# A change to a kernel

A Trainium2 kernel in raw Bass. Each change is traced through the code before it is run; then its result is given, and at the end why.

## The inputs

From the reference program:

~~~python
kernel_name = 'mk_seq_preln_d2_jaxref_r8_393f93'
~~~

The reference program's inputs, by name, type and shape:

~~~text
L0_attn_x: float32 [16, 512, 128]
L0_attn_w_dw: float32 [128, 3]
L0_attn_w_pw: float32 [128, 128]
L0_attn_w_qkv: float32 [384, 128]
L0_attn_w_o: float32 [128, 128]
L0_attn_w_gate: float32 [128, 128]
L0_attn_b_gate: float32 [128]
L0_attn_ln_g: float32 [128]
L0_attn_ln_b: float32 [128]
L0_attn_w_moe_gate: float32 [4, 128]
L0_attn_w1: float32 [4, 512, 128]
L0_attn_b1: float32 [4, 512]
L0_attn_w2: float32 [4, 128, 512]
L0_attn_b2: float32 [4, 128]
L0_ffn_gate_w: float32 [8, 128]
L0_ffn_expert_w1: float32 [8, 128, 256]
L0_ffn_expert_w2: float32 [8, 256, 128]
L0_ffn_ln_gamma: float32 [128]
L0_ffn_ln_beta: float32 [128]
L1_attn_Wq: float32 [128, 128]
L1_attn_Wk: float32 [128, 128]
L1_attn_Wv: float32 [128, 128]
L1_ffn_wr: float32 [128, 8]
L1_ffn_br: float32 [8]
L1_ffn_w1: float32 [8, 128, 512]
L1_ffn_b1: float32 [8, 512]
L1_ffn_w2: float32 [8, 512, 128]
L1_ffn_b2: float32 [8, 128]
~~~

## The kernel

This version passes the check below. Parts that the changes do not touch are left out, as marked.

~~~python
from contextlib import ExitStack
from dataclasses import dataclass
import numpy as np
import concourse.bass as bass
from concourse import mybir
F32 = mybir.dt.float32
F32R = mybir.dt.float32r
BF16 = mybir.dt.bfloat16
I32 = mybir.dt.int32
U32 = mybir.dt.uint32
ALU = mybir.AluOpType
ACT = mybir.ActivationFunctionType
AX = mybir.AxisListType
P = 128
# ... lines 15 to 22 left out
EXPERTS = 8
# ... lines 24 to 27 left out
SLOT = 256
REGION = TOKENS + SLOT
NSLOT = 40
DEPTH = 8
SPARE = (NSLOT - TOKENS // SLOT) * SLOT
# ... lines 33 to 55 left out
def _const_columns():
    at = 0
    for name, n in [("ident", P), ("cos", SEQ), ("sin", SEQ), ("tri", P), ("block", P),
                    ("heads", HEADS), ("sel", MOE * P), ("before", P), ("ids", TILES), ("iota", EXPERTS),
                    ("region", EXPERTS), ("slots", NSLOT)]:
# ... lines 61 to 64 left out
def program(nc, x, wsmall, consts, w1t, w2t, wr0, wr1, out):
    rows_dram = [nc.dram_tensor(f"rows{i}", (ROWS, ROW[i]), F32, kind="Internal").ap() for i in range(2)]
    mid_dram = nc.dram_tensor("mid", (NSLOT * SLOT, P), F32, kind="Internal").ap()
    with ExitStack() as ctx:
        def sb(name, shape, dt=F32):
            return ctx.enter_context(nc.sbuf_tensor(name, shape, dt))
# ... lines 71 to 73 left out
        before = sb("before", [P, P], BF16)
# ... lines 75 to 78 left out
        slot_row = sb("slot_row", [P, NSLOT], I32)
        slot_expert = sb("slot_expert", [P, NSLOT], I32)
# ... lines 81 to 90 left out
        scattered = [[ctx.enter_context(nc.semaphore(f"scattered{layer}_{u}")) for u in range(1 + layer)] for layer in range(2)]
        stored = [[ctx.enter_context(nc.semaphore(f"stored{layer}_{u}")) for u in range(DEPTH)] for layer in range(2)]
        shared = dict(nc=nc, X=X, w=w, c=c, PS=PS, before=before, ones=ones,
                      minus_half=minus_half, eps=eps, scratch=scratch)
        slots = dict(slot_row=slot_row, slot_expert=slot_expert, where=where)
# ... lines 96 to 102 left out
        with ExitStack() as sems:
            routed(0, sems=sems, rows=rows_dram[0], weights=wr0, dest=mid_dram, stored=stored[0], **slots, **shared)
            softmax_attention(sems=sems, mid=mid_dram, rows=rows_dram[1], scattered=scattered[1], **slots, **shared)
            routed(1, sems=sems, rows=rows_dram[1], weights=wr1, dest=out, stored=stored[1], **slots, **shared)
# ... lines 107 to 111 left out
def after_previous(eng, sem, b, per=1):
    if not (isinstance(b, int) and b == 0):
# ... lines 114 to 117 left out
def setup(nc, sems, wsmall, consts, W, C, X, w, c, PS, before, ones, minus_half, eps, scratch):
    with ExitStack() as ctx:
# ... lines 120 to 123 left out
        def _(sp):
            sp.dma_start(W[:, :], wsmall).then_inc(weights_in, 16)
            sp.dma_start(C[:, :], consts).then_inc(consts_in, 16)
            sp.wait_ge(weights_in, 16)
            sp.wait_ge(consts_in, 16)
# ... lines 129 to 135 left out
            nc.vector.tensor_copy(before[:, :], c("before"))
# ... lines 137 to 139 left out
def attention_front(nc, sems, X, w, c, PS, before, ones, minus_half, eps, scratch, H, LG, x):
    with ExitStack() as ctx:
        def sb(name, shape, dt=F32):
            return ctx.enter_context(nc.sbuf_tensor(name, shape, dt))
        def sem(name):
            return sems.enter_context(nc.semaphore("a_" + name))
# ... lines 146 to 206 left out
        def diagonal(t, u, tile):
            base = t[:, u, tile, 0, 0:1]
            ap = [list(base.ap[0]), [P + HD, 4], [4 * HD, 4], [1, HD]]
            return bass.AP(tensor=base.tensor, offset=base.offset, ap=ap)
        def tokens(t, b):
            return t[:, bass.ds(b * CT, CT), :]
        def since(b, n):
            return not isinstance(b, int) or b >= n
# ... lines 215 to 227 left out
        def _(sp):
            def load(b):
                after_previous(sp, x_in, b, 16)
                src = x[bass.ds(b, 1), :, :].rearrange("o (c p) d -> p (o c) d", p=P)
                sp.dma_start(X[:, bass.ds(b * CT, CT), :], src).then_inc(x_in, 16)
            def stack(b, u):
                for which, (src, dst, signal) in enumerate([(qphi, qr, q_stacked), (kphi, kr, k_stacked)]):
                    sp.wait_ge(phi_ready, 2 * b + which + 1)
                    for j in range(4):
                        sp.dma_start(dst[32 * j:32 * j + HD, u, :, :], src[32 * j:32 * j + 32, u, :]).then_inc(signal, 16)
            def steps(b, u, n, f, c_):
                if n is not None:
                    load(n)
                if f is not None:
                    stack(f, 1 - u)
            stages(sp, steps)
            sp.wait_ge(x_in, 16 * BATCHES)
# ... lines 245 to 300 left out
        def _(pe):
# ... lines 302 to 313 left out
            def project(b, u, name, n):
                pe.wait_ge(x1_ready, b + 1)
                after_previous(pe, qk_read, b, 2)
                if since(b, 2):
# ... lines 318 to 458 left out
        def _(act):
# ... lines 460 to 466 left out
            def normalise(b):
                act.wait_ge(shift1_ready, b + 1)
                after_previous(act, xnT_psum, b)
                for t in range(CT):
                    xt = X[:, bass.ds(b * CT + t, 1), :].rearrange("p o d -> p (o d)")
                    ins = nc.scalar.activation(xn[:, t, :], xt, ACT.Identity, bias=shift[:, t:t + 1], scale=rstd[:, t:t + 1])
                ins.then_inc(xn_ready, 1)
            def copy_x1(b, u):
                act.wait_ge(pw_psum, b + 1)
                if since(b, 2):
# ... lines 477 to 487 left out
            def copy_v(b, u):
                act.wait_ge(v_psum, b + 1)
                if since(b, 2):
# ... lines 491 to 521 left out
            def scale_h(b):
                act.wait_ge(zT_psum, b + 1)
                nc.scalar.activation(h[:, :], PS[:, 7, :], ACT.Identity, bias=w("ln_b"), scale=w("ln_g")).then_inc(h_ready, 1)
                nc.scalar.activation(H[:, bass.ds(b * SEQ, SEQ)], PS[:, 7, :], ACT.Identity, bias=w("ln_b"),
                                     scale=w("ln_g")).then_inc(H_ready, 1)
            def copy_logits(b):
                act.wait_ge(lg_psum, b + 1)
                nc.scalar.activation(LG[:, bass.ds(b * (CT * MOE), CT * MOE)], PS[:, 7, 0:CT * MOE],
# ... lines 530 to 564 left out
        def _(dve):
            def stats(b):
                dve.wait_ge(x_in, 16 * b + 16)
                after_previous(dve, shift1_ready, b)
                for t in range(CT):
                    xt = X[:, bass.ds(b * CT + t, 1), :].rearrange("p o d -> p (o d)")
# ... lines 571 to 676 left out
def mixture(nc, sems, X, w, c, PS, before, ones, minus_half, eps, scratch, H, LG, w1t, w2t, rows, slot_row, slot_expert, where, scattered):
    with ExitStack() as ctx:
        def sb(name, shape, dt=F32):
            return ctx.enter_context(nc.sbuf_tensor("m_" + name, shape, dt))
        def sem(name):
            return sems.enter_context(nc.semaphore("m_" + name))
# ... lines 683 to 696 left out
        S = sb("S", [P, 3, SEQ])
# ... lines 698 to 711 left out
        routing = Routing(0, ctx, nc, sems, X, w, c, PS, before, ones, minus_half, eps, scratch, rows, slot_row, slot_expert, where,
# ... lines 713 to 726 left out
        def two_before(eng, sem, b, e):
            if e >= 2 or not isinstance(b, int) or b:
                eng.wait_ge(sem, MOE * b + (e - 1))
        def route(step, eng, b):
            if b is not None:
                step(eng, b, 0, b)
# ... lines 733 to 751 left out
        def _(sp):
            sp.dma_start(raw1[:, :], w1t).then_inc(w1_in, 16)
            sp.dma_start(raw2[:, :], w2t).then_inc(w2_in, 16)
            routing.sp_padding(sp)
# ... lines 756 to 765 left out
        def _(pe):
# ... lines 767 to 817 left out
            def one(b, v, p, r):
                for n in range(N):
                    if n == 0:
                        route(routing.pe_count, pe, r)
                    if b is not None:
                        up(b, v, n)
                        if n == 2:
                            if isinstance(b, int) and b == 0:
# ... lines 826 to 874 left out
        def _(dve):
# ... lines 876 to 899 left out
            def split_rows(b, v):
                rows = H[:, bass.ds(b * SEQ, SEQ)]
# ... lines 902 to 912 left out
            def one(b, v, p, r):
                for n in range(N):
# ... lines 915 to 917 left out
                    if n == 7 and p is not None:
                        dve.wait_ge(back_psum, MOE * p + MOE)
                        xb = X[:, bass.ds(p * CT, CT), :]
# ... lines 921 to 923 left out
                    if b is not None:
                        if n == 0:
                            after_previous(dve, gT_psum, b)
                            nc.vector.tensor_copy(gp[:, :].rearrange("p (t e) -> p t e", t=CT),
                                                  gparts[:, bass.ds(b * CT, CT), :]).then_inc(gp_ready, 1)
# ... lines 929 to 937 left out
                    if n == 5 and b is not None and not (isinstance(b, int) and b == BATCHES - 1):
# ... lines 939 to 945 left out
class Routing:
    def __init__(self, layer, ctx, nc, sems, X, w, c, PS, before, ones, minus_half, eps, scratch, rows, slot_row, slot_expert, where,
                 bank, scattered, x_ready):
        self.layer, self.nc, self.X, self.c, self.before, self.ones = layer, nc, X, c, before, ones
        self.minus_half, self.eps, self.scratch, self.rows = minus_half, eps, scratch, rows
        self.slot_row, self.slot_expert, self.where, self.x_ready = slot_row, slot_expert, where, x_ready
        width = ROW[layer]
        self.buffers = buffers = len(scattered)
        self.router = w(f"router{layer}")
        self.bias = w("br1")
        self.bank = PS[:, bank, :]
        def sb(name, shape, dt=F32):
            return ctx.enter_context(nc.sbuf_tensor(f"r{layer}_" + name, shape, dt))
        def sem(name):
            return sems.enter_context(nc.semaphore(f"r{layer}_" + name))
# ... lines 961 to 985 left out
        self.slot_at = sb("slot_at", [P, NSLOT])
        self.number = sb("number", [P, NSLOT])
        self.skipped = sb("skipped", [P, NSLOT])
        self.over = sb("over", [P, EXPERTS, NSLOT])
        self.passed = sb("passed", [P, NSLOT, EXPERTS])
# ... lines 991 to 1016 left out
    def dve_begin(self, dve):
        nc = self.nc
        nc.vector.tensor_copy(self.base[:, :], self.c("region")).then_inc(self.place_step, 1)
        if not self.layer:
            nc.vector.memset(self.where.index[:, :], 0)
        nc.vector.memset(self.row[:, :, :, P:ROW[self.layer]], 0.0).then_inc(self.place_step, 1)
        dve.wait_ge(self.place_step, 2)
    def dve_statistics(self, dve, b, u, turn):
        nc = self.nc
        wait_apart(dve, nc, self.x_ready, b + 1, self.scratch)
        for t in range(CT):
            xt = self.X[:, bass.ds(b * CT + t, 1), :].rearrange("p o d -> p (o d)")
# ... lines 1029 to 1033 left out
    def dve_normalise(self, dve, b, u, turn):
        nc = self.nc
        dve.wait_ge(self.rstd_ready, b + 1)
        if not isinstance(turn, int) or turn:
            dve.wait_ge(self.scattered[u], 16 * CT * turn)
        for t in range(CT):
            xt = self.X[:, bass.ds(b * CT + t, 1), :].rearrange("p o d -> p (o d)")
# ... lines 1041 to 1043 left out
        if self.layer:
            nc.vector.tensor_copy(self.row[:, u, :, COL_ID:COL_ID + 1], self.c("ids")[:, bass.ds(b * CT, CT)].unsqueeze(2))
    def dve_pick(self, dve, b, u, turn):
# ... lines 1047 to 1051 left out
        if self.layer:
# ... lines 1053 to 1064 left out
        if not self.layer:
# ... lines 1066 to 1074 left out
    def dve_gate(self, dve, b, u, turn):
        if self.layer:
# ... lines 1077 to 1089 left out
    def dve_place(self, dve, b, u, turn):
# ... lines 1091 to 1102 left out
        if not self.layer:
            nc.vector.tensor_copy(self.where.row[:, bass.ds(b * CT, CT)], self.pos[:, :])
        nc.vector.tensor_copy(self.posi[:, u, :], self.pos[:, :]).then_inc(self.pos_ready, 1)
    def dve_end(self, dve):
# ... lines 1107 to 1109 left out
        nc.vector.tensor_scalar(self.slot_at[:, :], self.c("slots"), float(SLOT), None, ALU.mult).then_inc(table, 1)
        dve.wait_ge(table, 2)
        by_expert = [P, EXPERTS, NSLOT]
# ... lines 1113 to 1118 left out
        if not self.layer:
            nc.vector.tensor_scalar(self.where.jump[:, :], self.tiles[:, :], -float(SLOT), float(REGION), ALU.mult, ALU.add)
        nc.vector.tensor_scalar(self.jump[:, :], self.tiles[:, :], -float(SLOT), float(REGION), ALU.mult, ALU.add).then_inc(table, 1)
        dve.wait_ge(table, 6)
        by_slot = [P, NSLOT, EXPERTS]
# ... lines 1124 to 1128 left out
        nc.vector.tensor_scalar(self.slot_expert[:, :], self.number[:, :], float(EXPERTS - 1), None, ALU.min).then_inc(table, 1)
# ... lines 1130 to 1136 left out
    def pool_begin(self, pool):
# ... lines 1138 to 1141 left out
        if self.layer:
# ... lines 1143 to 1156 left out
    def pool_scatter(self, pool, b, u, turn):
        nc = self.nc
        if not self.layer:
            pool.wait_ge(self.tv_ready, b + 1)
        pool.wait_ge(self.pos_ready, b + 1)
        if self.layer:
# ... lines 1163 to 1165 left out
        for t in range(CT):
            nc.gpsimd.indirect_dma_start(
                out=self.rows, out_offset=bass.IndirectOffsetOnAxis(ap=self.posi[:, u, t:t + 1], axis=0),
# ... lines 1169 to 1182 left out
        for t in range(CT):
            mm = nc.tensor.matmul(self.bank[:, t * EXPERTS:(t + 1) * EXPERTS], self.xT[:, t * P:(t + 1) * P], self.router,
                                  start=True, stop=True)
        mm.then_inc(self.lg_psum, 1)
    def pe_count(self, pe, b, u, turn):
        nc = self.nc
        pe.wait_ge(self.hot_ready, b + 1)
        flat = self.hot[:, :, :].rearrange("p t e -> p (t e)")
        C0 = CT * EXPERTS
        nc.tensor.matmul(self.bank[:, C0:2 * C0], self.before[:, :], flat, start=True, stop=True, skip_group_check=True)
        for d in range(1, CT):
            nc.tensor.matmul(self.bank[:, C0 + d * EXPERTS:2 * C0], self.ones[:, :], flat[:, 0:(CT - d) * EXPERTS],
                             start=False, stop=True, skip_group_check=True)
        for t in range(CT):
            mm = nc.tensor.matmul(self.bank[:, 2 * C0:2 * C0 + EXPERTS], self.ones[:, :], self.hot[:, t, :],
                                  start=(t == 0), stop=(t == CT - 1))
        mm.then_inc(self.count_psum, 1)
    def act_copy_xT(self, act, b, u, turn):
        nc = self.nc
        act.wait_ge(self.xT_psum, b + 1)
        after_previous(act, self.lg_psum, b)
        nc.scalar.activation(self.xT[:, :], self.bank, ACT.Copy).then_inc(self.xT_ready, 1)
    def act_copy_x(self, act, b, u, turn):
        nc = self.nc
        nc.scalar.activation(self.row[:, u, :, COL_X:COL_X + P], self.X[:, bass.ds(b * CT, CT), :], ACT.Copy).then_inc(self.x_copied, 1)
    def sp_padding(self, sp):
        sp.wait_ge(self.cleared, 1)
        spare = self.rows[EXPERTS * REGION:, :].rearrange("(n p) r -> p n r", p=P)
        for s in range(SPARE // SLOT):
            sp.dma_start(spare[:, 2 * s:2 * s + 2, :], self.padding[:, :, :]).then_inc(self.padded, 16)
        sp.wait_ge(self.ends_ready, 1)
        for e in range(EXPERTS):
            end = sp.value_load(self.padi[0:1, e:e + 1], min_val=e * REGION, max_val=e * REGION + TOKENS)
            sp.dma_start(self.rows[bass.ds(end, SLOT), :].rearrange("(n p) r -> p n r", p=P),
                         self.padding[:, :, :]).then_inc(self.padded, 16)
        sp.wait_ge(self.padded, 16 * (SPARE // SLOT + EXPERTS))
def routed(layer, nc, sems, X, w, c, PS, before, ones, minus_half, eps, scratch, rows, weights, dest, slot_row, slot_expert, where, stored):
    chunks = (2, 4)[layer]
    B1 = 2 * chunks * P
    B2 = B1 + chunks
    with ExitStack() as ctx:
        def sb(name, shape, dt=F32):
            return ctx.enter_context(nc.sbuf_tensor(f"f{layer}_" + name, shape, dt))
        def sem(name):
            return sems.enter_context(nc.semaphore(f"f{layer}_" + name))
        row = sb("row", [P, DEPTH, 2, ROW[layer]])
        wt = sb("wt", [P, DEPTH, weights.shape[2]])
        xT = sb("xT", [P, 2, SLOT])
        hid = sb("hid", [P, 2, chunks, SLOT])
        y = sb("y", [P, 2, 2, P])
        xb = sb("xb", [P, 2, 2, P])
        st = sb("st", [P, 2, 2, 6])
        mv = sb("mv", [P, 2, 2, 2])
        ve = sb("ve", [P, 2, 2])
        rstd = sb("rstd", [P, 2, 2])
        centred = sb("centred", [P, 2, 2, P])
        res = sb("res", [P, DEPTH, 2, P])
        token = sb("token", [P, DEPTH, 2], I32)
        told = sb("told", [P, CT])
        rows_in = [sem(f"rows_in{u}") for u in range(DEPTH)]
        weights_in = [sem(f"weights_in{u}") for u in range(DEPTH)]
        xT_psum = sem("xT_psum"); xT_ready = sem("xT_ready"); h_psum = sem("h_psum")
        hid_ready = sem("hid_ready"); out_psum = sem("out_psum"); y_ready = sem("y_ready"); stats = sem("stats")
        mv_ready = sem("mv_ready"); ve_done = sem("ve_done"); rstd_ready = sem("rstd_ready")
        xb_ready = sem("xb_ready"); centred_ready = sem("centred_ready")
        found = sem("found"); res_ready = sem("res_ready"); told_done = sem("told_done")
        block = ctx.enter_context(nc.Block())
        ident = c("ident")
        def over_slots(eng, step):
            turns = NSLOT // DEPTH
            for s in range(DEPTH):
                step(s, s, 0)
            with eng.Fori(1, turns - 1) as i:
                for u in range(DEPTH):
                    step(i * DEPTH + u, u, i)
            for u in range(DEPTH):
                step(NSLOT - DEPTH + u, u, turns - 1)
        def since(s, n):
            return not isinstance(s, int) or s >= n
        def last(s):
            return isinstance(s, int) and s == NSLOT - 1
        @block.sync
        def _(sp):
            def store(s, u):
                sp.wait_ge(res_ready, s + 1)
                sp.dma_start(dest[bass.ds(s * SLOT, SLOT), :].rearrange("(p a) d -> p a d", a=2), res[:, u, :, :]).then_inc(stored[u], 16)
            def step(s, u, turn):
                if not layer and since(s, DEPTH):
                    store(s - DEPTH if isinstance(s, int) else s + (-DEPTH), u)
                r = sp.value_load(slot_row[0:1, bass.ds(s, 1)], min_val=0, max_val=ROWS - SLOT)
                e = sp.value_load(slot_expert[0:1, bass.ds(s, 1)], min_val=0, max_val=EXPERTS - 1)
                if layer and since(s, DEPTH):
                    sp.wait_ge(res_ready, s - (DEPTH - 1))
                sp.dma_start(row[:, u, :, :], rows[bass.ds(r, SLOT), :].rearrange("(p a) r -> p a r", a=2)).then_inc(rows_in[u], 16)
                sp.dma_start(wt[:, u, :], weights[bass.ds(e, 1), :, :].rearrange("o p n -> (o p) n")).then_inc(weights_in[u], 16)
            over_slots(sp, step)
            if not layer:
                for u in range(DEPTH):
                    store(NSLOT - DEPTH + u, u)
                for u in range(DEPTH):
                    sp.wait_ge(stored[u], 16 * NSLOT // DEPTH)
        @block.gpsimd
        def _(pool):
            def inverse_deviation(s, v):
                pool.wait_ge(mv_ready, s + 1)
                nc.gpsimd.tensor_tensor(ve[:, v, :], mv[:, v, :, 1], eps[:, 0:2], ALU.add).then_inc(ve_done, 1)
                pool.wait_ge(ve_done, s + 1)
                nc.gpsimd.tensor_tensor(rstd[:, v, :], ve[:, v, :], minus_half[:, 0:2], ALU.pow).then_inc(rstd_ready, 1)
            def store(s, u):
                pool.wait_ge(res_ready, s + 1)
                after_previous(pool, told_done, s)
                nc.gpsimd.tensor_tensor(told[:, :], minus_half[:, :], minus_half[:, :], ALU.mult).then_inc(told_done, 1)
                for a in range(2):
                    nc.gpsimd.indirect_dma_start(
                        out=dest, out_offset=bass.IndirectOffsetOnAxis(ap=token[:, u, a:a + 1], axis=0),
                        in_=res[:, u, a, :], in_offset=None, bounds_check=TOKENS - 1, oob_is_err=False).then_inc(stored[u], 16)
            def step(s, u, turn):
                if layer:
                    store(s, u)
                    return
                inverse_deviation(s, u % 2)
            over_slots(pool, step)
            if layer:
                for u in range(DEPTH):
                    pool.wait_ge(stored[u], 32 * NSLOT // DEPTH)
        @block.tensor
        def _(pe):
            def turn_rows(s, u, turn):
                pe.wait_ge(rows_in[u], 16 * (turn + 1))
                for a in range(2):
                    mm = nc.tensor.transpose(PS[:, u % 2, a * P:(a + 1) * P], row[:, u, a, 0:P], ident)
                mm.then_inc(xT_psum, 1)
            def up(s, u, turn):
                pe.wait_ge(weights_in[u], 16 * (turn + 1))
                pe.wait_ge(xT_ready, s + 1)
                for f in range(chunks):
                    bank, half = divmod(f, 2)
                    mm = nc.tensor.matmul(PS[:, 2 + 2 * (u % 2) + bank, half * SLOT:(half + 1) * SLOT],
                                          wt[:, u, f * P:(f + 1) * P], xT[:, u % 2, :], start=True, stop=True)
                mm.then_inc(h_psum, 1)
            def down(s, u):
                pe.wait_ge(hid_ready, s + 1)
                if since(s, 2):
                    pe.wait_ge(res_ready if layer else y_ready, s - 1)
                v = u % 2
                for a in range(2):
                    for f in range(chunks):
                        mm = nc.tensor.matmul(PS[:, 6 + v, a * P:(a + 1) * P], hid[:, v, f, a * P:(a + 1) * P],
                                              wt[:, u, (chunks + f) * P:(chunks + f + 1) * P],
                                              start=(f == 0), stop=(f == chunks - 1))
                mm.then_inc(out_psum, 1)
            turn_rows(0, 0, 0)
            def step(s, u, turn):
                if not last(s):
                    turn_rows(s + 1, (u + 1) % DEPTH, turn + (u + 1) // DEPTH)
                up(s, u, turn)
                if since(s, 1):
                    down(s + (-1), (u - 1) % DEPTH)
            over_slots(pe, step)
            down(NSLOT - 1, DEPTH - 1)
        @block.scalar
        def _(act):
            nc.scalar.preload_act_table(ACT.Gelu)
            def copy_xT(s, v):
                act.wait_ge(xT_psum, s + 1)
                nc.scalar.activation(xT[:, v, :], PS[:, v, 0:SLOT], ACT.Copy).then_inc(xT_ready, 1)
            def gelu(s, u):
                act.wait_ge(h_psum, s + 1)
                if since(s, 2):
                    act.wait_ge(out_psum, s - 1)
                v = u % 2
                if layer:
                    for f in range(chunks):
                        bank, half = divmod(f, 2)
                        ins = nc.scalar.activation(hid[:, v, f, :], PS[:, 2 + 2 * v + bank, half * SLOT:(half + 1) * SLOT],
                                                   ACT.Gelu, bias=wt[:, u, B1 + f:B1 + f + 1])
                else:
                    ins = nc.scalar.activation(hid[:, v, :, :].rearrange("p f t -> p (f t)"), PS[:, 2 + 2 * v, :], ACT.Gelu)
                ins.then_inc(hid_ready, 1)
            def gate(s, u, turn):
                act.wait_ge(out_psum, s + 1)
                if since(s, 2):
                    act.wait_ge(centred_ready, s - 1)
                v = u % 2
                for a in range(2):
                    ins = nc.scalar.activation(y[:, v, a, :], PS[:, 6 + v, a * P:(a + 1) * P], ACT.Copy,
                                               scale=row[:, u, a, COL_TV:COL_TV + 1])
                ins.then_inc(y_ready, 1)
            copy_xT(0, 0)
            def step(s, u, turn):
                if not last(s):
                    copy_xT(s + 1, (u + 1) % 2)
                gelu(s, u)
                if not layer and since(s, 1):
                    gate(s + (-1), (u - 1) % DEPTH, turn)
            over_slots(act, step)
            if not layer:
                gate(NSLOT - 1, DEPTH - 1, None)
        @block.vector
        def _(dve):
            def take_token(s, u, turn):
                dve.wait_ge(rows_in[u], 16 * (turn + 1))
                if since(s, DEPTH):
                    dve.wait_ge(stored[u], 32 * turn)
                nc.vector.tensor_copy(token[:, u, :].unsqueeze(2), row[:, u, :, COL_ID:COL_ID + 1])
            def add_x(s, u, turn):
                v = u % 2
                dve.wait_ge(weights_in[u], 16 * (turn + 1))
                if since(s, 2):
                    dve.wait_ge(res_ready, s - 1)
                nc.vector.tensor_tensor(xb[:, v, :, :], row[:, u, :, COL_X:COL_X + P],
                                        wt[:, u, B2:B2 + P].unsqueeze(1).to_broadcast([P, 2, P]), ALU.add).then_inc(xb_ready, 1)
                dve.wait_ge(xb_ready, s + 1)
                dve.wait_ge(out_psum, s + 1)
                nc.vector.tensor_tensor(res[:, u, :, :], PS[:, 6 + v, 0:SLOT].rearrange("p (a d) -> p a d", a=2),
                                        xb[:, v, :, :], ALU.add).then_inc(res_ready, 1)
            def find_tokens(dve):
                by_tile = [P, TILES, EXPERTS]
                nc.vector.tensor_scalar(where.limit[:, :], c("region"), float(REGION), None, ALU.add).then_inc(found, 1)
                dve.wait_ge(found, 1)
                nc.vector.tensor_tensor(where.passed[:, :, :], where.row[:, :].unsqueeze(2).to_broadcast(by_tile),
                                        where.limit[:, :].unsqueeze(1).to_broadcast(by_tile), ALU.is_ge).then_inc(found, 1)
                dve.wait_ge(found, 2)
                nc.vector.tensor_tensor(where.passed[:, :, :], where.passed[:, :, :],
                                        where.jump[:, :].unsqueeze(1).to_broadcast(by_tile), ALU.mult).then_inc(found, 1)
                dve.wait_ge(found, 3)
                nc.vector.tensor_reduce(where.back[:, :], where.passed[:, :, :], AX.X, ALU.add).then_inc(found, 1)
                dve.wait_ge(found, 4)
                nc.vector.tensor_tensor(where.index[:, 0:TILES], where.row[:, :], where.back[:, :], ALU.subtract).then_inc(found, 1)
            def statistics(s, u):
                v = u % 2
                if since(s, 2):
                    dve.wait_ge(res_ready, s - 1)
                dve.wait_ge(y_ready, s + 1)
                for a in range(2):
                    nc.vector.bn_stats(st[:, v, a, :], y[:, v, a, :]).then_inc(stats, 1)
                wait_apart(dve, nc, stats, 2 * s + 2, scratch)
                for a in range(2):
                    ins = nc.vector.bn_aggr(mv[:, v, a, :], st[:, v, a, :])
                ins.then_inc(mv_ready, 1)
            def close(s, u, turn):
                v = u % 2
                if since(s, DEPTH):
                    dve.wait_ge(stored[u], 16 * turn)
                dve.wait_ge(mv_ready, s + 1)
                for a in range(2):
                    ins = nc.vector.scalar_tensor_tensor(centred[:, v, a, :], y[:, v, a, :], mv[:, v, a, 0:1], w("gamma"),
                                                         ALU.subtract, ALU.mult)
                ins.then_inc(centred_ready, 1)
                dve.wait_ge(centred_ready, s + 1)
                dve.wait_ge(rstd_ready, s + 1)
                for a in range(2):
                    ins = nc.vector.scalar_tensor_tensor(res[:, u, a, :], centred[:, v, a, :], rstd[:, v, a:a + 1],
                                                         w("beta"), ALU.mult, ALU.add)
                ins.then_inc(res_ready, 1)
            def step(s, u, turn):
                if layer:
                    take_token(s, u, turn)
                    add_x(s, u, turn)
                    return
                statistics(s, u)
                if since(s, 1):
                    close(s + (-1), (u - 1) % DEPTH, turn - (u == 0))
            if not layer:
                find_tokens(dve)
            over_slots(dve, step)
            if not layer:
                close(NSLOT - 1, DEPTH - 1, NSLOT // DEPTH - 1)
def softmax_attention(nc, sems, X, w, c, PS, before, ones, minus_half, eps, scratch, mid, rows, slot_row, slot_expert, where, scattered):
    with ExitStack() as ctx:
        def sb(name, shape, dt=F32):
            return ctx.enter_context(nc.sbuf_tensor("s_" + name, shape, dt))
        def sem(name):
            return sems.enter_context(nc.semaphore("s_" + name))
        qk = sb("qk", [P, P])
        st = sb("st", [P, CT, 6])
        mv = sb("mv", [P, CT, 2])
        ve = sb("ve", [P, CT])
        rstd = sb("rstd", [P, CT])
        xn = sb("xn", [P, CT, P])
        xT = sb("xT", [P, 2, SEQ])
        yT = sb("yT", [P, 2, SEQ])
        v = sb("v", [P, 2, CT, P])
        G = sb("G", [P, 2, CT, P])
        where_now = sb("where_now", [P, 2, CT], I32)
        told = sb("told", [P, CT])
        nmax = sb("nmax", [P, CT])
        total = sb("total", [P, CT])
        inverse = sb("inverse", [P, 2, CT])
        prob = sb("prob", [P, 2, SEQ])
        probT = sb("probT", [P, 2, SEQ])
        fetched = [sem(f"fetched{u}") for u in range(2)]
        located = sem("located"); told_done = sem("told_done"); added = sem("added"); qk_psum = sem("qk_psum"); qk_ready = sem("qk_ready")
        ln = sem("ln"); ln_stats = sem("ln_stats"); ve_done = sem("ve_done"); rstd_ready = sem("rstd_ready")
        xn_ready = sem("xn_ready"); xT_psum = sem("xT_psum"); xT_ready = sem("xT_ready")
        y_psum = sem("y_psum"); y_ready = sem("y_ready"); v_psum = sem("v_psum"); v_ready = sem("v_ready")
        score_psum = sem("score_psum"); max_ready = sem("max_ready"); prob_ready = sem("prob_ready")
        pT_psum = sem("pT_psum"); pT_ready = sem("pT_ready"); out_psum = sem("out_psum")
        inv_step = sem("inv_step"); x_ready = sem("x_ready")
        block = ctx.enter_context(nc.Block())
        ident = c("ident")
        routing = Routing(1, ctx, nc, sems, X, w, c, PS, before, ones, minus_half, eps, scratch, rows, slot_row, slot_expert, where,
                          bank=7, scattered=scattered, x_ready=x_ready)
        def stages(eng, f, a, route):
            for step in f(0, 0):
                step()
            a(0, 0, f(1, 1), [])
            a(1, 1, f(2, 0), route(0, 0, 0))
            a(2, 0, f(3, 1), route(1, 1, 0))
            with eng.Fori(1, (BATCHES - 2) // 2) as i:
                for u in range(2):
                    b = i * 2 + (1 + u)
                    a(b, 1 - u, f(b + 1, u), route(i * 2 + u, u, i))
            a(BATCHES - 1, 1, [], route(BATCHES - 2, 0, BATCHES // 2 - 1))
            for step in route(BATCHES - 1, 1, BATCHES // 2 - 1):
                step()
        def steps(eng, *which):
            return lambda b, u, turn: [lambda step=step: step(eng, b, u, turn) for step in which]
        @block.sync
        def _(sp):
            routing.sp_padding(sp)
        @block.gpsimd
        def _(pool):
            def f(b, u):
                def rstd_step():
                    pool.wait_ge(ln_stats, b + 1)
                    nc.gpsimd.tensor_tensor(ve[:, :], mv[:, :, 1], eps[:, 0:CT], ALU.add).then_inc(ve_done, 1)
# ... lines 1510 to 1512 left out
            def fetch(b, u):
                if not isinstance(b, int) or b >= 2:
                    pool.wait_ge(added, b + (-1))
                nc.gpsimd.tensor_copy(where_now[:, u, :], where.index[:, bass.ds(b * CT, CT)]).then_inc(located, 1)
                pool.wait_ge(located, b + 1)
                nc.gpsimd.tensor_tensor(told[:, :], minus_half[:, :], minus_half[:, :], ALU.mult).then_inc(told_done, 1)
                for t in range(CT):
                    nc.gpsimd.indirect_dma_start(
                        out=G[:, u, t, :], out_offset=None, in_=mid,
                        in_offset=bass.IndirectOffsetOnAxis(ap=where_now[:, u, t:t + 1], axis=0)).then_inc(fetched[u], 16)
            def a(b, u, nxt, sent):
                for step in sent[:1] + nxt:
                    step()
                if not isinstance(b, int) or b < BATCHES - 1:
                    fetch(b + 2, u)
                for step in sent[1:]:
                    step()
# ... lines 1530 to 1607 left out
        def _(act):
# ... lines 1609 to 1620 left out
            def a(b, u, nxt, sent):
                def exps(t):
# ... lines 1623 to 1625 left out
                    elif not (isinstance(b, int) and b == 0):
# ... lines 1627 to 1646 left out
        def _(dve):
            dve.wait_ge(qk_psum, 1)
            nc.vector.tensor_copy(qk[:, :], PS[:, 1, 0:P]).then_inc(qk_ready, 1)
            def f(b, u):
                def stats():
                    dve.wait_ge(fetched[u], 8 * CT * b + 8 * CT * (2 - u))
                    xb = X[:, bass.ds(b * CT, CT), :]
                    nc.vector.tensor_tensor(xb, xb, G[:, u, :, :], ALU.add).then_inc(added, 1)
                    wait_apart(dve, nc, added, b + 1, scratch)
                    for t in range(CT):
                        nc.vector.bn_stats(st[:, t, :], X[:, bass.ds(b * CT + t, 1), :].rearrange("p o d -> p (o d)")).then_inc(ln, 1)
# ... lines 1658 to 1661 left out
                def normalise():
                    dve.wait_ge(rstd_ready, b + 1)
                    for t in range(CT):
                        xt = X[:, bass.ds(b * CT + t, 1), :].rearrange("p o d -> p (o d)")
# ... lines 1666 to 1669 left out
            def a(b, u, nxt, sent):
# ... lines 1671 to 1691 left out
                def add_residual():
                    dve.wait_ge(inv_step, 2 * b + 2)
                    dve.wait_ge(out_psum, CT * b + CT)
                    for t in range(CT):
                        xt = X[:, bass.ds(b * CT + t, 1), :].rearrange("p o d -> p (o d)")
# ... lines 1697 to 1721 left out
def _constants():
# ... lines 1723 to 1741 left out
    t["slots"] = np.broadcast_to(np.arange(NSLOT), (P, NSLOT))
# ... lines 1743 to 1781 left out
~~~

## The check

Each version is built for the chip and then run in the instruction-level simulator with its race detector on. The run must end, and the outputs must be finite and agree with the reference within bounds. A version can fail by a data race, a semaphore race, a deadlock, NaN or inf, wrong values, a read of memory that it has not written, or a refusal by the build. The simulator fills memory that was never written with NaN and refuses most reads of bytes that still belong to an earlier tile.

## Change 1, to the kernel above

~~~diff
--- before.py
+++ after.py
@@ -1326,9 +1326,10 @@
                     pe.wait_ge(res_ready if layer else y_ready, s - 1)
                 v = u % 2
                 for a in range(2):
+                    e = pe.value_load(slot_expert[0:1, bass.ds(s, 1)], min_val=0, max_val=EXPERTS - 1)
                     for f in range(chunks):
                         mm = nc.tensor.matmul(PS[:, 6 + v, a * P:(a + 1) * P], hid[:, v, f, a * P:(a + 1) * P],
-                                              wt[:, u, (chunks + f) * P:(chunks + f + 1) * P],
+                                              wt[:, bass.ds(e,1), (chunks + f) * P:(chunks + f + 1) * P].rearrange("p o f -> p (o f)"),
                                               start=(f == 0), stop=(f == chunks - 1))
                 mm.then_inc(out_psum, 1)
             turn_rows(0, 0, 0)
~~~

### Trace

1. One hunk, in `down` of `routed`, used by both layers.
   - It adds a `pe.value_load` of `slot_expert[0:1, s]` into a PE register, once per `a`.
   - The moving operand changes from `wt[:, u, ...]` to `wt[:, bass.ds(e,1), ...].rearrange("p o f -> p (o f)")`. Column range, PSUM bank `6 + v`, flags and semaphores stay.

2. Is the new operand legal? `wt` is `[P, DEPTH, n]` with DEPTH 8. `e` lies in 0..7, since `slot_expert` is clamped by `float(EXPERTS - 1)`, so `bass.ds(e,1)` stays inside. The slice is [128, 1, 128], rearranged to [128, 128]. That is the old shape, with a register-held start and partitions still in dim 0. The sync block does the same kind of load with `sp.value_load(slot_expert[0:1, bass.ds(s, 1)], ...)`, twice per step over 24 traced steps. `down` now makes two per call over 24 calls, the same count. Nothing printed refuses it.

3. Is `slot_expert` written before PE reads it? `dve_end` writes it in the routing phase, in an earlier block. The sync block of `routed` reads it with no semaphore either, relying on the same block boundary, and nothing inside `routed` writes it. For `down(s + (-1), ...)` the index is 0 at s = 1 and 39 at the tail, both within NSLOT = 40. This read closes.

4. What does dimension 1 of `wt` mean? The load is `sp.dma_start(wt[:, u, :], weights[bass.ds(e, 1), ...])`. The second axis is therefore the ring position u = s mod 8, and the expert number only selects the DRAM source. The new code indexes the ring by expert.

5. Which positions get read? `slot_expert` comes from comparing slot starts with per-expert tile ends, so slots are grouped by expert in rising order. With 40 slots over 8 experts, an expert typically has several. Take expert 0 holding slots 0 to 3.
   - s=0: e=0, u=0, the right bytes.
   - s=1, 2, 3: e=0, reading `wt[:, 0]`, which holds slot 0's load. That is expert 0's weights, so equal values from a foreign ring position.
   - s=4: e=1, reading `wt[:, 1]`. That holds slot 1's load, again expert 0, while expert 1 is needed. The value is wrong.

6. Could the first reads meet unwritten bytes? `down(0)` follows `up(1, 1, 0)`, so `weights_in[0]` and `weights_in[1]` have been waited. With grouped slots e does not exceed s early on unless experts are empty. NaN is not the typical first event.

7. What protects `wt[:, 0]` against its refill for slot 8? In layer 0 the sync step for s=8 first runs `store(0, 0)`, with `sp.wait_ge(res_ready, 1)`, then issues the DMA into `wt[:, 0, :]`. DVE raises `res_ready` to 1 in `close(0)`, called after `statistics(1)`, which waits `y_ready` 2. That needs `out_psum` 2. So the refill is ordered after `down(0)` and `down(1)`, and nothing more.

8. Is `down(2)` or `down(3)`, reading `wt[:, 0]` with e=0, ordered against that DMA? PE waits there on `hid_ready`, `y_ready` s-1 and, through `up`, `weights_in[3]` and `weights_in[4]`. None of these is `weights_in[0]` at 32, so the read is not placed after the write. The DMA waits only `res_ready` 1, so the write is not placed after the read. A DMA read and write of one buffer have no order here except by semaphore, and the Trainium skill's DMA page names the completion semaphore as the ordering available. Nothing orders this pair.

9. A middle trip: slots 16 to 19 use expert 4 if each has four, and read `wt[:, 4]`. Its refills for slots 12 and 20 are tracked by `weights_in[4]`. `down(16)` has waited `weights_in[0]` and `weights_in[1]` for its neighbours. `up(12)` waited for slot 12's fill. The slot 20 refill is gated by `res_ready` 13, which implies `down(13)` only. PE reads at 16 to 19 are again loose against it. At the last slots e=7 reads position 7, which has had its final load at slot 39; slots 36 to 38 can meet that load before `up(39)` waits for it.

10. Layer 1 has the same form. Its refill waits `res_ready` s-7, which for s=8 is 1, coming directly after `down(0)`; there even `down(1)` with e=0 is unordered.

11. Weighing: two faults exist. The values are wrong from roughly slot 4 in layer 0. The unordered PE read against the weight refill exists from `down(2)` on, follows from missing edges under any timing, and is caught during the run, before outputs are compared. The forecast is a data race on `wt`, with wrong values behind it.

Verdict before the run: it fails with a data race (chance of passing: 2 in 100).

### Result

The version failed with a data race.

~~~text
RaceCondition: Single-core race (core 0)
WRITE(f0_wt) without proper synchronization with prior op READ(f0_wt) which is PE instruction #4997, but this WRITE is only synchronized with PE instructions through #4982. The current op is SDMA packets on HWDGE queue of SP (qSPDynamicHW) engines 0,1,2,3,4,5,6,7,8,9,10,11,12,13,14,15 (#182 on engine 0).
Prior Instruction I-8108 :  PE Matmult out=[dt.float32@PS_set+3712:[[4096, 128], [1, 128]]] in=[dt.float32@f0_wt_set:R[PE_tmp_8106][[4096, 128], [1, 128]], dt.float32@f0_hid_set+640:[[1024, 128], [1, 128]]] start_tensor_calc=True stop_tensor_calc=False tile_size=(128, 128) tile_position=(0, 0) 
Current Instruction I-7160 :  SP DMACopy out=[dt.float32@f0_wt_set:[[4096, 128], [1, 512]], R64[SP_bcreg0_lo:SP_bcreg0_hi]] in=[dt.float32@wr0_set:R[SP_tmp_7158][[512, 128], [1, 512]], R64[SP_bcreg0_lo:SP_bcreg0_hi]] queue=qSPDynamicHW mode=Copy oob_is_err=True cce_op=AluOpType.bypass single_packet=False ant_dge_precooked=True  update:S[f0_weights_in0]+=16
~~~

## Trying a fix

Step 8, after step 4, found it: #4997 reads `f0_wt` at `R[PE_tmp_8106]` for an odd slot (`f0_hid_set+640`, v = 1), and SP's refill of position 0 orders only PE #4982. Expert indexing needs storage indexed by expert, filled once and waited for.

~~~diff
--- before.py
+++ after.py
@@ -1228,4 +1228,5 @@
         row = sb("row", [P, DEPTH, 2, ROW[layer]])
         wt = sb("wt", [P, DEPTH, weights.shape[2]])
+        resident = sb("resident", [P, EXPERTS, chunks * P])
         xT = sb("xT", [P, 2, SLOT])
         hid = sb("hid", [P, 2, chunks, SLOT])
@@ -1242,4 +1243,5 @@
         rows_in = [sem(f"rows_in{u}") for u in range(DEPTH)]
         weights_in = [sem(f"weights_in{u}") for u in range(DEPTH)]
+        resident_in = sem("resident_in")
         xT_psum = sem("xT_psum"); xT_ready = sem("xT_ready"); h_psum = sem("h_psum")
         hid_ready = sem("hid_ready"); out_psum = sem("out_psum"); y_ready = sem("y_ready"); stats = sem("stats")
@@ -1264,4 +1266,5 @@
         @block.sync
         def _(sp):
+            sp.dma_start(resident[:, :, :], weights[:, :, chunks * P:2 * chunks * P].rearrange("e p n -> p e n")).then_inc(resident_in, 16)
             def store(s, u):
                 sp.wait_ge(res_ready, s + 1)
@@ -1330,7 +1333,8 @@
                     for f in range(chunks):
                         mm = nc.tensor.matmul(PS[:, 6 + v, a * P:(a + 1) * P], hid[:, v, f, a * P:(a + 1) * P],
-                                              wt[:, bass.ds(e,1), (chunks + f) * P:(chunks + f + 1) * P].rearrange("p o f -> p (o f)"),
+                                              resident[:, bass.ds(e,1), f * P:(f + 1) * P].rearrange("p o f -> p (o f)"),
                                               start=(f == 0), stop=(f == chunks - 1))
                 mm.then_inc(out_psum, 1)
+            pe.wait_ge(resident_in, 16)
             turn_rows(0, 0, 0)
             def step(s, u, turn):
~~~

`resident` is written once by a DMA whose full count PE awaits, and never refilled, so `down` may index it by `e`. Its columns are those `down` used, so values agree. The ring keeps its existing guards for `up`, biases and `add_x`. New costs per partition are 8 KiB in layer 0 and 16 KiB in layer 1, plus one semaphore per layer. The left-out allocations make the space total the main risk; it likely fits. Chance of passing: 86 in 100.

The patched version passed the check.

The pass confirms the forecast: `resident` built, fitted and gave agreeing values; the patched version was not run on a chip. The patch cures the fault and keeps `down` indexed by `e`. Filling `resident` once is enough but not a need: storage indexed by expert could also be refilled under waits that order each refill against its readers. It gives up the space named, and PE's first transpose now waits for the whole `resident` load. The refills of `wt` still bring the second-layer columns, which `down` no longer reads; those could be trimmed.

## Why change 1 failed

The rule, from the code and the message: a refill must be ordered after every reader of the old bytes, and every reader of the new bytes must be ordered after its full count. Before the change, `down(s)` read position u, and `res_ready` s + 1, awaited before slot s + 8 loads, covered that read. The code shows harm on a chip too: position `e` can hold another expert's weights, and nothing holds the DMA behind the late reads.

The trace in hindsight. The forecast of a data race was right; steps 4, 7 and 8 decided it.

Two ranges in step 9 are false. "PE reads at 16 to 19 are again loose against it" should end at 18: `down(19)` runs in step 20 after `up(20)`, which waits for slot 20's refill on `weights_in[4]`. The other is "slots 36 to 38 can meet that load before `up(39)` waits for it". `down(38)` runs in step 39 after `up(39)`, so of these only 36 and 37 precede that wait. Step 8 speaks of "A DMA read and write of one buffer"; the read is PE's. Step 2's "twice per step" holds only with the load of `slot_row` counted in; SP loads `slot_expert` once per step.

Step 5's grouping, and with it "roughly slot 4" and the expert numbers in step 9, rests on left-out lines of `dve_end`. The first result settles that the register-held operand builds and that the race is met before any comparison. The wrong values of the changed version were never compared. The patched version still indexes by `e` and passes, because position `e` of `resident` holds expert `e`'s weights and no refill writes there.

To carry over. When an edit changes the index into a ring buffer, check what that axis counts, then check that every reader that can now reach a position is ordered against each refill of it: before the refill, as through the refill's wait, or after it, as through a wait for its full count.
